# A change to a kernel

A Trainium2 kernel in raw Bass. Each change is traced through the code before it is run; then its result is given, and at the end why.

## The inputs

From the reference program:

~~~python
kernel_name = 'mk_metaformer_d2_conv_nchw256_r2_ea43e9'
~~~

The reference program's inputs, by name, type and shape:

~~~text
x: float32 [8, 128, 64, 64]
L0_conv_w1: float32 [32, 128]
L0_conv_b1: float32 [32]
L0_conv_bn_gamma: float32 [32]
L0_conv_bn_beta: float32 [32]
L0_conv_bn_mean: float32 [32]
L0_conv_bn_var: float32 [32]
L0_conv_w2: float32 [196, 32]
L0_conv_b2: float32 [196]
L0_ffn_gate_w: float32 [128, 8]
L0_ffn_gate_b: float32 [8]
L0_ffn_w1: float32 [8, 128, 512]
L0_ffn_b1: float32 [8, 512]
L0_ffn_w2: float32 [8, 512, 128]
L0_ffn_b2: float32 [8, 128]
L1_conv_weight: float32 [128, 128, 3, 3]
L1_conv_bias: float32 [128]
L1_ffn_W_gat: float32 [128, 16]
L1_ffn_att_src: float32 [4, 4]
L1_ffn_att_dst: float32 [4, 4]
L1_ffn_b_gat: float32 [16]
L1_ffn_ln_gamma: float32 [16]
L1_ffn_ln_beta: float32 [16]
L1_ffn_W1: float32 [4, 128, 256]
L1_ffn_b1: float32 [4, 256]
L1_ffn_W2: float32 [4, 256, 128]
L1_ffn_b2: float32 [4, 128]
L1_ffn_edge_index: int32 [2, 524288]
~~~

## The kernel

This version passes the check below. Parts that the changes do not touch are left out, as marked.

~~~python
from contextlib import ExitStack
import numpy as np
import concourse.bass as bass
from concourse import mybir
ALU = mybir.AluOpType
ACT = mybir.ActivationFunctionType
AX = mybir.AxisListType
F32 = mybir.dt.float32
BF16 = mybir.dt.bfloat16
I32 = mybir.dt.int32
P = 128
B, H, W = 8, 64, 64
HW = H * W
M = B * HW
TILES = HW // P
NT = 512
# ... lines 17 to 20 left out
OUT = 5
IN = OUT + KS - 1
# ... lines 23 to 30 left out
NEDGE = 16 * M
# ... lines 32 to 35 left out
COUNT1 = FE - B * COUNT0
E0, F0 = 8, 512
CAP = -(-5 * M // (4 * E0))
SLOTS = E0 * CAP
# ... lines 40 to 113 left out
class EdgeCount:
# ... lines 115 to 136 left out
    def load(self, sp, i):
        sp.dma_start(self.raw[:, 0], self.dst[:, bass.ts(i, self.C)]).then_inc(self.loaded, 16)
# ... lines 139 to 164 left out
def involution_and_routing(nc, passed, x, x1, xb, keep, edges, ln, ident, w):
    slots_all, gates_all = keep
    with ExitStack() as ctx:
        sb = lambda n, s, d: ctx.enter_context(nc.sbuf_tensor(f"a_{n}", s, d))
        sem = lambda n: ctx.enter_context(nc.semaphore(n))
        bank = [ctx.enter_context(nc.psum_tensor(f"a_bank{i}", [P, NT], F32)) for i in range(8)]
# ... lines 171 to 193 left out
        R = lambda n, d=F32: sb(n, [P, TILES, E0], d)
# ... lines 195 to 200 left out
        ln.use([bank[0][:], bank[1][:]], bank[2])
# ... lines 202 to 249 left out
        hist = EdgeCount(nc, sb, sem, dst[:, 0:B * COUNT0], counts, bank[0][:, 0:NHI], COUNT0, len(order), "cnta")
        LAG = 3
        def sums(act, i, v):
            a, (b0, b1) = v // 3, cols[v % 3]
            act.wait_ge(sum_psum, NS * i + (v + 1))
            for g in range(G):
# ... lines 256 to 259 left out
                last = nc.scalar.copy(dst, src)
# ... lines 261 to 263 left out
        def _(sp):
# ... lines 265 to 275 left out
            with sp.Fori(0, B) as i:
# ... lines 277 to 279 left out
                sp.dma_start(x1[i], xs[:]).then_inc(x1_stored, 16)
                sp.wait_ge(ln.centred, 2 * LT * i + 2 * LT)
                sp.wait_ge(x1_stored, 16 * i + 16)
                sp.sem_inc(passed, 1)
            sp.dma_start(x1[B], xs[:]).then_inc(x1_stored, 16)
            sp.wait_ge(x1_stored, 16 * (B + 1))
        @block.gpsimd
        def _(pool):
            pool.sem_inc(ht_free, 1)
            nc.gpsimd.memset(xp[:], 0.0).then_inc(setup, 1)
            ln.constants(pool)
# ... lines 291 to 301 left out
            with pool.Fori(0, B) as i:
                pool.wait_ge(ln.normed, 2 * LT * i + LT)
                for a in range(PR):
                    if a >= 2:
                        pool.wait_ge(patch_psum, NX4 * i + (PR * (a - 1) - 1) // 4 + 1)
                    pool.sem_inc(passed, 1)
                    rows = xp[:, OUT * a:OUT * a + IN]
                    nc.gpsimd.tensor_copy(
                        xq[a % 2].rearrange("p (b r c) -> p b r c", r=IN, c=IN),
                        bass.AP(tensor=rows.tensor, offset=rows.offset,
                                ap=[list(rows.ap[0]), [OUT, PR], [PI, IN], [1, IN]])).then_inc(patch_rows, 1)
# ... lines 313 to 315 left out
                pool.sem_inc(passed, 1)
                for t in range(TILES):
                    nc.gpsimd.indirect_dma_start(
                        xb, bass.IndirectOffsetOnAxis(ap=sidx[:, t:t + 1], axis=0), ht[:, t], None,
# ... lines 320 to 323 left out
        def _(pe):
            pe.wait_ge(setup, 7)
            pe.wait_ge(ln.made, 5)
            pe.wait_ge(setup_v, 5)
            pe.wait_ge(consts, 96)
            with pe.Fori(0, B) as i:
                pe.wait_ge(loaded, 16 * i + 16)
                ln.tensor(pe, xs, 2 * i)
                for t in range(LT):
                    pe.wait_ge(ln.normed, 2 * LT * i + (t + 1))
# ... lines 334 to 350 left out
                def transposed(u):
# ... lines 352 to 355 left out
                    for z in range(4 * u, min(4 * u + 4, NP)):
                        a, b = z // PR, z % PR
                        mm = nc.tensor.transpose(bank[4 + u % 2][0:KIN, (z % 4) * P:(z % 4 + 1) * P],
                                                 xq[a % 2][:, b * KIN:(b + 1) * KIN], ident[:])
# ... lines 360 to 396 left out
                ln.tensor(pe, xs, 2 * i + 1)
                pe.wait_ge(ln.normed, 2 * LT * i + 2 * LT)
                for t in range(LT):
                    if t >= 4:
                        pe.wait_ge(tok_act, LT * i + (t - 3))
                    for k in range(4):
                        mm = nc.tensor.transpose(bank[t % 4][:, k * P:(k + 1) * P],
                                                 xc[:, t * NT + k * P:t * NT + (k + 1) * P], ident[:])
# ... lines 405 to 415 left out
        def _(act):
# ... lines 417 to 420 left out
            with act.Fori(0, B) as i:
                act.wait_ge(loaded, 16 * i + 16)
                ln.scalar(act, xc, eps6, 2 * i)
# ... lines 424 to 446 left out
                ln.scalar(act, xc, eps5, 2 * i + 1)
# ... lines 448 to 454 left out
        def _(dve):
# ... lines 456 to 479 left out
            with dve.Fori(0, B) as i:
                hist.begin(dve, i)
                dve.wait_ge(loaded, 16 * i + 16)
                ln.vector(dve, xs, xc, lambda t: xp[:, 3 + 8 * t:11 + 8 * t, 3:3 + W], 2 * i)
# ... lines 484 to 493 left out
                def link(ins):
                    n[0] += 1
                    ins.then_inc(chain, 1)
                    dve.wait_ge(chain, K * i + n[0])
# ... lines 498 to 513 left out
                ln.vector(dve, xs, xc, lambda t: xc[:, t * NT:(t + 1) * NT].rearrange("p (r w) -> p r w", w=W),
# ... lines 515 to 548 left out
                nc.vector.tensor_copy(slots_all[:, bass.ts(i, TILES)], sg[:])
                nc.vector.tensor_tensor(gates_all[:, bass.ts(i, TILES)], prb[:], kept[:], ALU.mult)
# ... lines 551 to 556 left out
def experts(nc, passed, xb, yb, v, edges, ident, w):
# ... lines 558 to 560 left out
    with ExitStack() as ctx:
        sb = lambda n, s, d=F32: ctx.enter_context(nc.sbuf_tensor(f"b_{n}", s, d))
        sem = lambda n: ctx.enter_context(nc.semaphore(f"b_{n}"))
        bank = [ctx.enter_context(nc.psum_tensor(f"b_bank{i}", [P, NT], F32)) for i in range(8)]
# ... lines 565 to 575 left out
        hist = EdgeCount(nc, sb, sem, dst[:, B * COUNT0:], counts, bank[7][:, 0:NHI], COUNT1 // turns, TURN, "cntb",
# ... lines 577 to 589 left out
        yn = yb.rearrange("(n p k) d -> n p k d", p=P, k=4)
# ... lines 591 to 595 left out
        def _(sp):
# ... lines 597 to 600 left out
            with sp.Fori(0, E0 // 2) as i:
# ... lines 602 to 613 left out
                sp.sem_inc(passed, 1)
# ... lines 615 to 620 left out
        def _(pe):
            with pe.Fori(0, E0 // 2) as i:
                def turn(t):
# ... lines 624 to 626 left out
                    for k in range(4):
                        mm = nc.tensor.transpose(bank[t % 2][:, k * P:(k + 1) * P], tok[:, t % 4, k], ident[:])
# ... lines 629 to 662 left out
        def _(act):
            with act.Fori(0, E0 // 2) as i:
# ... lines 665 to 679 left out
                                             bias=b1[:, t // STEPS, f:f + 1]).then_inc(up_ready, 1)
                    if t >= 1:
                        store(act, i, t - 1)
                store(act, i, TURN - 1)
                for s in range(2):
                    act.wait_ge(y_stored[s], 16 * (TURN // 2) * i + 16 * (TURN // 2))
                    act.sem_inc(passed, 1)
        @block.vector
        def _(dve):
            hist.first(dve)
            with dve.Fori(0, E0 // 2) as i:
                hist.begin(dve, i)
                for t in range(TURN):
                    hist.make(dve, i, t)
                    if t % STEPS == 0:
                        dve.wait_ge(wload[t // STEPS], 64 * i + 64)
                    dve.wait_ge(down_psum, TURN * i + (t + 1))
                    if t >= 2:
                        dve.wait_ge(y_stored[t % 2], 16 * (TURN // 2) * i + 16 * (t // 2))
                    nc.vector.tensor_tensor(y[:, t % 2], bank[5 + t % 2][:].rearrange("p (k d) -> p k d", d=P),
                                            b2[:, t // STEPS].unsqueeze(1).broadcast_to([P, 4, P]),
                                            ALU.add).then_inc(y_ready, 1)
                hist.end(dve, i)
                for s in range(2):
                    dve.wait_ge(y_stored[s], 16 * (TURN // 2) * i + 16 * (TURN // 2))
NTL = M // P
K3 = 3
PC = W + K3 - 1
# ... lines 708 to 714 stand in the diff
        sem = lambda n: ctx.enter_context(nc.semaphore(f"c_{n}"))
        bank = [ctx.enter_context(nc.psum_tensor(f"c_bank{i}", [P, NT], F32)) for i in range(8)]
        xs = sb("xs", [P, HW])
        xc = sb("xc", [P, HW])
        xp = sb("xp", [P, PC, PC])
        yt = sb("yt", [P, TILES, P])
        yg = sb("yg", [P, TILES, P])
        yc = sb("yc", [P, TILES, P])
        mask = sb("mask", [P, TILES, P], I32)
        rl = sb("rl", [P, 2, NT])
        w9 = sb("w9", [P, K3 * K3, P])
        bias = sb("bias", [P, 1])
        wg = sb("wg", [P, HF + 2 * NH])
        att = sb("att", [P, 2, HF])
        prod = sb("prod", [P, 2, HF])
        zero = sb("zero", [P, 1])
        tr = sb("tr", [P, TILES, ROW])
        td = sb("td", [P, TILES, NH])
        sidx = sb("sidx", [P, TILES], I32)
        gate = sb("gate", [P, TILES])
        eps6 = sb("eps6", [P, 1])
        eps5 = sb("eps5", [P, 1])
        ln.use([bank[0][:], bank[1][:]], bank[2])
        RUN = 2 * B
        fidx = sb("fidx", [P, TILES], I32)
        spread = sem("spread")
        td_free = sem("td_free")
        consts, setup, setup_v = sem("consts"), sem("setup"), sem("setup_v")
        loaded = sem("loaded")
        slots_copied = sem("slots_copied")
        gathered = sem("gathered")
        clean = sem("clean")
        y_psum = sem("y_psum")
        x2_ready = sem("x2_ready")
        conv_psum = sem("conv_psum")
        conv_act = sem("conv_act")
# ... lines 751 to 756 stand in the diff
        NSTORE = 3
        block = ctx.enter_context(nc.Block())
        hn_d = hn.rearrange("(i t) p n -> i p t n", t=LT)
        rows_d = rows.rearrange("(i t p) c -> i p t c", p=P, t=TILES)
        adst_d = adst.rearrange("(i t p) c -> i p t c", p=P, t=TILES)
        @block.sync
        def _(sp):
            for dst, src in ((w9[:], w["conv"]), (bias[:], w["conv_b"]), (wg[:, 0:HF], w["gat"]),
                             (att[:, 0], w["att_src"].broadcast_to([P, HF])),
                             (att[:, 1], w["att_dst"].broadcast_to([P, HF]))):
                sp.dma_start(dst, src).then_inc(consts, 16)
            sp.dma_start(xs[:], x1[0]).then_inc(loaded, 16)
            with sp.Fori(0, B) as i:
                sp.wait_ge(x3_ready, LT * i + LT)
                sp.sem_inc(passed, 1)
                sp.dma_start(x3[i], xs[:]).then_inc(x3_stored, 16)
                sp.wait_ge(ln.centred, LT * RUN + 2 * LT * i + 2 * LT)
                sp.sem_inc(passed, 1)
                sp.wait_ge(x3_stored, 16 * i + 16)
                sp.sem_inc(passed, 1)
                sp.dma_start(xs[:], x1[i + 1]).then_inc(loaded, 16)
                sp.wait_ge(ln.normed, LT * RUN + 2 * LT * i + 2 * LT)
                sp.sem_inc(passed, 1)
                sp.dma_start(hn_d[i], xc[:].rearrange("p (t n) -> p t n", n=NT)).then_inc(stored, 16)
                sp.wait_ge(table_ready, 5 * i + 5)
                sp.sem_inc(passed, 1)
                sp.dma_start(rows_d[i], tr[:]).then_inc(stored, 16)
                sp.dma_start(adst_d[i], td[:]).then_inc(stored, 16)
                sp.wait_ge(stored, 16 * NSTORE * i + 16 * NSTORE)
                sp.sem_inc(buffers_free, 1)
            sp.wait_ge(loaded, 16 * (B + 1))
        @block.gpsimd
        def _(pool):
            for t, value in ((xp, 0.0), (eps6, 1e-6), (eps5, 1e-5), (zero, 0.0)):
                nc.gpsimd.memset(t[:], value).then_inc(setup, 1)
            def gather():
                for t in range(TILES):
                    nc.gpsimd.indirect_dma_start(yt[:, t], None, yb,
                                                 bass.IndirectOffsetOnAxis(ap=sidx[:, t:t + 1], axis=0)
# ... lines 796 to 800 left out
            with pool.Fori(0, B) as i:
                pool.wait_ge(clean, 7 * i + 2)
                pool.wait_ge(slots_copied, i + 2)
                pool.sem_inc(passed, 1)
                gather()
                pool.wait_ge(table_ready, 5 * i + 5)
                pool.sem_inc(passed, 1)
                for t in range(TILES):
                    nc.gpsimd.indirect_dma_start(v, bass.IndirectOffsetOnAxis(ap=fidx[:, t:t + 1], axis=0),
                                                 td[:, t], None, bounds_check=NEDGE - 1, oob_is_err=False
# ... lines 811 to 813 left out
            pool.wait_ge(gathered, 16 * TILES * (B + 1))
        @block.tensor
        def _(pe):
            pe.wait_ge(setup, 4)
            pe.wait_ge(consts, 80)
            pe.wait_ge(setup_v, 5)
            with pe.Fori(0, B) as i:
                pe.wait_ge(clean, 7 * i + 7)
                for t in range(LT):
                    if t >= 4:
                        pe.wait_ge(x2_ready, LT * i + (t - 3))
                    for k in range(4):
                        mm = nc.tensor.transpose(bank[t % 4][:, k * P:(k + 1) * P], yc[:, 4 * t + k], ident[:])
                    mm.then_inc(y_psum, 1)
                pe.wait_ge(x2_ready, LT * i + LT)
                ln.tensor(pe, xs, RUN + 2 * i)
                for t in range(LT):
                    pe.wait_ge(ln.normed, LT * RUN + 2 * LT * i + min(t + 2, LT))
                    if t >= 2:
                        pe.wait_ge(conv_act, LT * i + (t - 1))
                    for k in range(K3 * K3):
                        a, b = k // K3, k % K3
                        mm = nc.tensor.matmul(bank[4 + t % 2][:], w9[:, k], xp[:, 8 * t + a:8 * t + a + 8, b:b + W],
                                              start=(k == 0), stop=(k == K3 * K3 - 1))
                    mm.then_inc(conv_psum, 1)
                pe.wait_ge(x3_ready, LT * i + LT)
                ln.tensor(pe, xs, RUN + 2 * i + 1)
                pe.wait_ge(ln.normed, LT * RUN + 2 * LT * i + 2 * LT)
                C = HF + 2 * NH
                for q in range(2):
                    for t in range(TILES // 2):
                        z = q * TILES // 2 + t
                        mm = nc.tensor.matmul(bank[6 + q][:, t * C:(t + 1) * C], xc[:, z * P:(z + 1) * P], wg[:],
# ... lines 847 to 852 stand in the diff
            act.wait_ge(consts, 80)
            with act.Fori(0, B) as i:
                ln.scalar(act, xc, eps6, RUN + 2 * i)
                for t in range(LT):
                    act.wait_ge(conv_psum, LT * i + (t + 1))
                    if t >= 2:
                        act.wait_ge(x3_ready, LT * i + (t - 1))
# ... lines 860 to 865 stand in the diff
                nc.vector.tensor_copy(sidx[:], slots_all[:, bass.ts(j + 1, TILES)]).then_inc(slots_copied, 1)
                nc.vector.tensor_copy(gate[:], gates_all[:, bass.ts(j, TILES)]).then_inc(clean, 1)
            elif k == 1:
                dve.wait_ge(clean, 7 * j + 1)
                nc.vector.tensor_tensor(yg[:], yt[:], gate[:].unsqueeze(2).broadcast_to([P, TILES, P]),
                                        ALU.mult).then_inc(clean, 1)
            elif k == 2:
                dve.wait_ge(clean, 7 * j + 2)
                nc.vector.tensor_scalar(yc[:], yg[:], 1e4, -1e4, ALU.min, ALU.max).then_inc(clean, 1)
                nc.vector.tensor_scalar(mask[:], yg[:], 0.0, 0.0, ALU.mult, ALU.is_equal).then_inc(clean, 1)
            elif k == 3:
                dve.wait_ge(clean, 7 * j + 4)
                dve.sem_inc(passed, 1)
                nc.vector.copy_predicated(yc[:], mask[:], yg[:]).then_inc(clean, 1)
            elif k == 4:
                dve.wait_ge(clean, 7 * j + 5)
                nc.vector.tensor_tensor(mask[:], yg[:], yg[:], ALU.not_equal).then_inc(clean, 1)
            elif k == 5:
                dve.wait_ge(clean, 7 * j + 6)
                dve.sem_inc(passed, 1)
                nc.vector.copy_predicated(yc[:].rearrange("p a b -> p (a b)"), mask[:].rearrange("p a b -> p (a b)"),
                                          zero[:].broadcast_to([P, TILES * P])).then_inc(clean, 1)
        @block.vector
        def _(dve):
            dve.wait_ge(setup, 4)
            nc.vector.memset(gates_all[:, NTL:], 0.0)
            nc.vector.memset(slots_all[:, NTL:], 0).then_inc(setup_v, 1)
            dve.wait_ge(consts, 80)
            for k in range(2):
                nc.vector.tensor_tensor(prod[:, k], wg[:, 0:HF], att[:, k], ALU.mult).then_inc(setup_v, 1)
            dve.wait_ge(setup_v, 3)
            for k in range(2):
                nc.vector.tensor_reduce(wg[:, HF + NH * k:HF + NH * (k + 1)],
# ... lines 899 to 903 left out
            with dve.Fori(0, B) as i:
# ... lines 905 to 910 left out
                ln.vector(dve, xs, xc, lambda t: xp[:, 1 + 8 * t:9 + 8 * t, 1:1 + W], RUN + 2 * i)
# ... lines 912 to 916 left out
                ln.vector(dve, xs, xc, lambda t: xc[:, t * NT:(t + 1) * NT].rearrange("p (r w) -> p r w", w=W),
                          RUN + 2 * i + 1)
                dve.wait_ge(td_free, i + 1)
                nc.vector.tensor_copy(fidx[:], first_i[:, bass.ts(i, TILES)]).then_inc(table_ready, 1)
                for q in range(2):
                    dve.wait_ge(table_psum, 2 * i + (q + 1))
                    src = bank[6 + q][:, 0:TILES // 2 * (HF + 2 * NH)].rearrange("p (t c) -> p t c", c=HF + 2 * NH)
                    h = slice(q * TILES // 2, (q + 1) * TILES // 2)
                    nc.vector.tensor_copy(tr[:, h], src[:, :, 0:ROW]).then_inc(table_ready, 1)
                    nc.vector.tensor_copy(td[:, h], src[:, :, ROW:]).then_inc(table_ready, 1)
N = M
LF = FE.bit_length() - 1
RES = HF + 2 * NH
BIG = 1e30
def sort_edges(nc, src, dst, srcs, dsts, cont, ident):
    with ExitStack() as ctx:
        sb = lambda n, s, d=F32: ctx.enter_context(nc.sbuf_tensor(f"s_{n}", s, d))
        sem = lambda n: ctx.enter_context(nc.semaphore(f"s_{n}"))
        bank = [ctx.enter_context(nc.psum_tensor(f"s_bank{i}", [P, NT], F32)) for i in range(8)]
# ... lines 936 to 943 left out
        for k in range(1, LF + LP + 1):
            if k >= LF:
                steps.append(("sign", k, 0))
            if k > LF:
                steps.append(("turn", 0, 0))
                steps += [("rows", k, j - LF) for j in range(k - 1, LF - 1, -1)]
                steps.append(("turn", 1, 0))
            steps += [("both" if k < LF else "rows", k, j) for j in range(min(k, LF) - 1, -1, -1)]
# ... lines 952 to 980 left out
        def _(pe):
            for t, (back, a) in enumerate(turns):
                pe.wait_ge(turn_in, t + 1)
                for q in range(NTURN):
                    if t:
                        pe.wait_ge((turn_act, turn_dve)[q % 2], (NTURN // 2) * (t - 1) + q // 2 + 1)
                    for z in range(4):
# ... lines 988 to 990 left out
                        mm = nc.tensor.transpose(bank[q][:, z * P:(z + 1) * P], blk, ident[:])
                    mm.then_inc(turn_psum, 1)
        @block.scalar
        def _(act):
            for t in range(len(turns)):
                for q in range(0, NTURN, 2):
                    act.wait_ge(turn_psum, NTURN * t + q + 1)
                    nc.scalar.copy(bank_dst(t, q), bank[q][:].rearrange("p (b q) -> p b q", b=4)
                                   ).then_inc(turn_act, 1)
        @block.vector
        def _(dve):
# ... lines 1002 to 1017 left out
            for kind, k, j in steps:
# ... lines 1019 to 1037 left out
                elif kind == "rows":
# ... lines 1039 to 1063 left out
def node_ranges(nc, counts, ends, endtab, ident):
    last_i, first_i, has = ends
    with ExitStack() as ctx:
        sb = lambda n, s, d=F32: ctx.enter_context(nc.sbuf_tensor(f"h_{n}", s, d))
        sem = lambda n: ctx.enter_context(nc.semaphore(f"h_{n}"))
        ps = [ctx.enter_context(nc.psum_tensor(f"h_ps{i}", [P, NT], F32)) for i in range(2)]
        cum, tot = sb("cum", [P, NTL]), sb("tot", [P, NTL])
        endc, tmp = sb("endc", [P, NTL]), sb("tmp", [P, NTL])
# ... lines 1072 to 1090 left out
        def _(pe):
            pe.wait_ge(made, 3)
            nc.tensor.matmul(ps[0][:, 0:NTL], lower[:], counts[:], start=True, stop=True)
            nc.tensor.matmul(ps[0][:, NTL:2 * NTL], ones[:], counts[:], start=True, stop=True).then_inc(sums, 1)
            pe.wait_ge(chain, 4)
            for q in range(2):
                mm = nc.tensor.transpose(ps[1][:, q * P:(q + 1) * P], endc[:, q * P:(q + 1) * P], ident[:])
            mm.then_inc(sums, 1)
        @block.vector
        def _(dve):
            n = [0]
            def link(ins):
                n[0] += 1
                ins.then_inc(chain, 1)
                dve.wait_ge(chain, n[0])
            dve.wait_ge(sums, 1)
            link(nc.vector.tensor_copy(tot[:], ps[0][:, NTL:2 * NTL]))
            link(nc.vector.tensor_tensor_scan(cum[:], tot[:], tot[:], 0.0, ALU.add, ALU.bypass))
            link(nc.vector.tensor_tensor(cum[:], cum[:], tot[:], ALU.subtract))
            link(nc.vector.tensor_tensor(endc[:], cum[:], ps[0][:, 0:NTL], ALU.add))
            link(nc.vector.tensor_scalar(has[:], counts[:], 1.0, None, ALU.min))
            link(nc.vector.tensor_scalar(tmp[:], endc[:], -1.0, 0.0, ALU.add, ALU.max))
            link(nc.vector.tensor_copy(last_i[:, 0:NTL], tmp[:]))
            link(nc.vector.tensor_tensor(cum[:], endc[:], counts[:], ALU.subtract))
            link(nc.vector.tensor_scalar(tmp[:], has[:], -2.0 * NEDGE, 2.0 * NEDGE, ALU.mult, ALU.add))
            link(nc.vector.tensor_tensor(cum[:], cum[:], tmp[:], ALU.add))
            link(nc.vector.tensor_copy(first_i[:], cum[:]))
# ... lines 1118 to 1121 left out
def partition_starts(nc, adst, dsts, v):
    with ExitStack() as ctx:
        d0 = ctx.enter_context(nc.sbuf_tensor("v_d0", [P, 1], I32))
        a0 = ctx.enter_context(nc.sbuf_tensor("v_a0", [P, NH], F32))
# ... lines 1126 to 1134 left out
        def _(pool):
            pool.wait_ge(loaded, 16)
            nc.gpsimd.indirect_dma_start(a0[:], None, adst, bass.IndirectOffsetOnAxis(ap=d0[:], axis=0)
                                         ).then_inc(got, 16)
COMP = HF + NH
class Chain:
    def __init__(self, eng, sem, base=0):
        self.eng, self.sem, self.base, self.n = eng, sem, base, 0
# ... lines 1143 to 1149 left out
def edge_states(nc, passed, rows, srcs, cont, v, res, hn, ys, w):
# ... lines 1151 to 1153 left out
    with ExitStack() as ctx:
        sb = lambda n, s, d=F32: ctx.enter_context(nc.sbuf_tensor(f"e_{n}", s, d))
        sem = lambda n: ctx.enter_context(nc.semaphore(f"e_{n}"))
# ... lines 1157 to 1159 left out
        vd = sb("vd", [P, 2, U, NH])
        row = sb("row", [P, 2, U, ROW])
        neg = sb("neg", [P, U])
        dst = sb("dst", [P, 1 + U, NH])
        mx = sb("mx", [P, 1 + U, NH])
        score = sb("score", [P, U, NH])
        lrel = sb("lrel", [P, U, NH])
        dx = sb("dx", [P, 2, U, NH])
        ex = sb("ex", [P, 2, U, NH])
        msg = sb("msg", [P, U, NH, NE])
# ... lines 1170 to 1177 left out
        bank = [ctx.enter_context(nc.psum_tensor(f"e_bank{i}", [P, NT], F32)) for i in range(8)]
# ... lines 1179 to 1193 left out
        res_c = res.rearrange("(p n u) c -> n p u c", p=P, u=U)
        block = ctx.enter_context(nc.Block())
        @block.sync
        def _(sp):
# ... lines 1198 to 1206 left out
            for s in range(2):
                sp.dma_start(h[:, s], hn[s]).then_inc(h_loaded[s], 16)
            with sp.Fori(0, TURNS - 1) as i:
                for s in range(2):
                    flags(i, s)
                for s in range(2):
                    sp.wait_ge(up_psum, NF1 * TURN * i + NF1 * STEP * (s + 1))
                    sp.sem_inc(passed, 1)
                    sp.dma_start(h[:, s], hn[2 * i + 2 + s]).then_inc(h_loaded[s], 16)
# ... lines 1216 to 1244 left out
        def _(act):
# ... lines 1246 to 1249 left out
            with act.Fori(0, TURNS) as i:
# ... lines 1251 to 1257 left out
                for s in range(2):
# ... lines 1259 to 1268 left out
                    act.dma_start(ys[2 * i + s], y[:, s]).then_inc(y_stored[s], 16)
# ... lines 1270 to 1277 left out
        def _(pool):
            pool.sem_inc(rows_free, 2)
            with pool.Fori(0, TURNS) as i:
                for s in range(2):
                    pool.wait_ge(rows_free, 2 * i + s + 1)
                    pool.wait_ge(idx_ready, 2 * i + s + 1)
                    pool.sem_inc(passed, 1)
                    for u in range(U):
                        nc.gpsimd.indirect_dma_start(row[:, s, u], None, rows,
                                                     bass.IndirectOffsetOnAxis(ap=idx[:, s, u:u + 1], axis=0)
# ... lines 1288 to 1291 left out
        def _(dve):
# ... lines 1293 to 1302 left out
            with dve.Fori(0, TURNS) as i:
                for s in range(2):
# ... lines 1305 to 1310 left out
                    for h in range(NH):
# ... lines 1312 to 1316 left out
                    nc.vector.tensor_copy(idx[:, s], allidx[:, bass.ds((2 * i + s + 2) * U, U)]
                                          ).then_inc(idx_ready, 1)
                    link(nc.vector.tensor_tensor(score[:], row[:, s, :, HF:], dst[:, 1:], ALU.add))
                    link(nc.vector.scalar_tensor_tensor(out=lrel[:], in0=score[:], scalar=0.2, in1=score[:],
                                                        op0=ALU.mult, op1=ALU.max))
                    for h in range(NH):
# ... lines 1323 to 1325 left out
                    link(nc.vector.tensor_tensor(dx[:, 0], mx[:, 0:U], neg[:].unsqueeze(2).broadcast_to([P, U, NH]),
# ... lines 1327 to 1332 left out
                    link(nc.vector.tensor_tensor(msg[:], row[:, s, :, 0:HF].rearrange("p u (h e) -> p u h e", e=NE),
                                                 ex[:, 1].unsqueeze(3).broadcast_to([P, U, NH, NE]), ALU.mult))
                    dve.sem_inc(rows_free, 1)
                    for c in range(COMP):
                        h = c // NE if c < HF else c - HF
                        add = msg[:, :, c // NE, c % NE] if c < HF else ex[:, 1, :, h]
# ... lines 1339 to 1345 left out
def join_partitions(nc, res, dsts, endtab, ident):
    with ExitStack() as ctx:
        sb = lambda n, s, d=F32: ctx.enter_context(nc.sbuf_tensor(f"j_{n}", s, d))
        sem = lambda n: ctx.enter_context(nc.semaphore(f"j_{n}"))
        ps = ctx.enter_context(nc.psum_tensor("j_ps", [P, NT], F32))
        pb = ctx.enter_context(nc.psum_tensor("j_pb", [P, NT], F32))
        ends = sb("ends", [P, RES])
# ... lines 1353 to 1357 left out
        x3 = sb("x3", [P, 3, COMP])
# ... lines 1359 to 1373 left out
        def _(sp):
            slow = dict(allow_slow_non_contiguous=True)
            sp.dma_start(ends[:], res.rearrange("(p f) c -> p f c", p=P)[:, FE - 1]).then_inc(loaded, 16)
# ... lines 1377 to 1381 left out
        def _(pool):
# ... lines 1383 to 1385 left out
            nc.gpsimd.indirect_dma_start(place[:], None, endtab, bass.IndirectOffsetOnAxis(ap=gi[:, 0:1], axis=0)
                                         ).then_inc(got, 16)
            pool.wait_ge(asked, 2)
            nc.gpsimd.indirect_dma_start(rr[:], None, res, bass.IndirectOffsetOnAxis(ap=gi[:, 0:1], axis=0)
                                         ).then_inc(got, 16)
            pool.wait_ge(asked, 3)
            nc.gpsimd.indirect_dma_start(res, bass.IndirectOffsetOnAxis(ap=gi[:, 1:2], axis=0), new[:], None,
# ... lines 1393 to 1395 left out
        def _(pe):
            pe.wait_ge(made, 2)
            pe.wait_ge(exps, 1)
            for k in range(3):
                mm = nc.tensor.transpose(ps[0:COMP, k * P:(k + 1) * P], x3[:, k], ident[:])
            mm.then_inc(turned, 1)
            pe.wait_ge(exps, 3)
            nc.tensor.transpose(pb[:, 0:COMP], xc[:, 0:P], ident[0:COMP, 0:COMP])
            nc.tensor.transpose(pb[:, COMP:2 * COMP], mc[:, 0:P], ident[0:COMP, 0:COMP]).then_inc(turned, 1)
# ... lines 1405 to 1411 left out
        def _(dve):
# ... lines 1413 to 1418 left out
            nc.vector.tensor_copy(x3[:, 0], ends[:, 0:COMP])
            nc.vector.tensor_copy(by_head(x3[:, 1, 0:HF]), ends[:, COMP:].unsqueeze(2).broadcast_to([P, NH, NE]))
            nc.vector.tensor_copy(x3[:, 1, HF:], ends[:, COMP:])
            nc.vector.tensor_copy(x3[:, 2], df[:, 0:1].broadcast_to([P, COMP])).then_inc(exps, 1)
# ... lines 1423 to 1431 left out
            link(nc.vector.tensor_tensor(dx[:, 0], dx[:, 0], mc[:, 1:], ALU.subtract))
            nc.vector.tensor_tensor(dx[:, 1], t3[:, 1], mc[:, 1:], ALU.subtract).then_inc(exps, 1)
            dve.wait_ge(exped, 1)
            link(nc.vector.tensor_tensor(dx[:, 1], dx[:, 1], t3[:, 0], ALU.mult))
            nc.vector.tensor_tensor_scan(xc[:, 1:], dx[:, 0], dx[:, 1], 0.0, ALU.mult, ALU.add).then_inc(exps, 1)
            dve.wait_ge(got, 16)
            link(nc.vector.tensor_copy(pf[:, 0:1], place[:]))
            link(nc.vector.tensor_copy(pf[:, 1:2], first[:]))
            link(nc.vector.tensor_scalar(pf[:, 0:1], pf[:, 0:1], -1.0, None, ALU.add))
            nc.vector.tensor_copy(gi[:, 0:1], pf[:, 0:1]).then_inc(asked, 1)
            link(nc.vector.tensor_tensor(pf[:, 1:2], pf[:, 0:1], pf[:, 1:2], ALU.subtract))
            link(nc.vector.tensor_scalar(pf[:, 1:2], pf[:, 1:2], float(FE), None, ALU.is_lt))
            link(nc.vector.tensor_tensor(pf[:, 2:3], df[:, 1:2], df[:, 2:3], ALU.is_equal))
            link(nc.vector.tensor_tensor(pf[:, 1:2], pf[:, 1:2], pf[:, 2:3], ALU.mult))
            link(nc.vector.tensor_scalar(pf[:, 1:2], pf[:, 1:2], -2.0 * NEDGE, 2.0 * NEDGE, ALU.mult, ALU.add))
            link(nc.vector.tensor_tensor(pf[:, 0:1], pf[:, 0:1], pf[:, 1:2], ALU.add))
            nc.vector.tensor_copy(gi[:, 1:2], pf[:, 0:1])
            dve.wait_ge(turned, 2)
            link(nc.vector.tensor_copy(fr[:], pb[:, 0:2 * COMP].rearrange("p (k c) -> p k c", k=2)))
            dve.wait_ge(got, 32)
            nc.vector.tensor_copy(by_head(d2[:, 0, 0:HF]), rr[:, COMP:].unsqueeze(2).broadcast_to([P, NH, NE]))
            link(nc.vector.tensor_copy(d2[:, 0, HF:], rr[:, COMP:]))
            link(nc.vector.tensor_tensor(mn[:], d2[:, 0], fr[:, 1], ALU.max))
            link(nc.vector.tensor_tensor(d2[:, 0], d2[:, 0], mn[:], ALU.subtract))
            nc.vector.tensor_tensor(d2[:, 1], fr[:, 1], mn[:], ALU.subtract).then_inc(exps, 1)
            dve.wait_ge(exped, 2)
            link(nc.vector.tensor_tensor(new[:, 0:COMP], rr[:, 0:COMP], d2[:, 0], ALU.mult))
            link(nc.vector.tensor_tensor(d2[:, 1], d2[:, 1], fr[:, 0], ALU.mult))
# ... lines 1460 to 1466 stand in the diff
    GT = max(GROUPS) * TILES
    with ExitStack() as ctx:
        sb = lambda n, s, d=F32: ctx.enter_context(nc.sbuf_tensor(f"f_{n}", s, d))
        sem = lambda n: ctx.enter_context(nc.semaphore(f"f_{n}"))
        wide = [ctx.enter_context(nc.psum_tensor(f"f_wide{i}", [P, 2, NT], F32)) for i in range(2)]
        bank = [ctx.enter_context(nc.psum_tensor(f"f_bank{i}", [P, NT], F32)) for i in range(2)]
        xo = sb("xo", [P, 2, HW])
        ye = sb("ye", [P, RING, NE, NT])
        prod = sb("prod", [P, 2, NE, NT])
        acc = sb("acc", [P, 2, 2, NT])
        gt = sb("gt", [P, 2, K1, P])
        pick = sb("pick", [P, LT, NE])
# ... lines 1479 to 1486 stand in the diff
        es_, mh_, mn_, d0_, d1_, den_ = (F4(n) for n in ("es", "mh", "mn", "d0", "d1", "den"))
        agg_ = sb("agg", [P, GT, HF])
# ... lines 1489 to 1495 stand in the diff
        gates_ready, gates_psum, gates_turned = sem("gates_ready"), sem("gates_psum"), sem("gates_turned")
        spread, scaled = sem("spread"), sem("scaled")
        halved, summed = sem("halved"), sem("summed")
        out_ready = sem("out_ready")
        stored = [sem(f"stored{s}") for s in range(2)]
        STEPS = B * LT
        first = [sum(GROUPS[:k]) for k in range(len(GROUPS))]
        group_of = [k for k, size in enumerate(GROUPS) for _ in range(size)]
# ... lines 1504 to 1511 stand in the diff
                if r >= RING:
                    sp.wait_ge(scaled, 2 * (r - RING + 1))
                sp.dma_start(ye[:, r % RING], ys[r]).then_inc(y_loaded[r % RING], 16)
        @block.gpsimd
        def _(pool):
            nc.gpsimd.iota(e4[:], pattern=[[1, NE]], base=-NE, channel_multiplier=0,
                           allow_small_or_imprecise_dtypes=True).then_inc(made, 1)
            for n in range(B):
                if n >= AHEAD:
                    pool.wait_ge(out_ready, LT * (n - AHEAD + 1))
                for t in range(n * TILES, (n + 1) * TILES):
                    nc.gpsimd.indirect_dma_start(st[:, t], None, res,
                                                 bass.IndirectOffsetOnAxis(ap=last_i[:, t:t + 1], axis=0)
                                                 ).then_inc(got[group_of[n]], 16)
            for k, size in enumerate(GROUPS):
                pool.wait_ge(got[k], 16 * TILES * size)
        @block.tensor
        def _(pe):
            def gates(n):
                pe.wait_ge(gates_ready, group_of[n] + 1)
                if n >= 2:
                    pe.wait_ge(gates_turned, n - 1)
                nc.tensor.transpose(bank[n % 2][:, 0:P], g[:, n * TILES:(n + 1) * TILES].rearrange(
                    "p t e -> p (t e)"), ident[:]).then_inc(gates_psum, 1)
            def share(r):
                n, t = divmod(r, LT)
                if t == 0:
# ... lines 1539 to 1547 left out
            for r in range(STEPS):
                n, t = divmod(r, LT)
                if t == 0:
                    gates(n)
                share(r)
        @block.scalar
        def _(act):
            def load(n):
                act.dma_start(xo[:, n % 2], x3[n]).then_inc(x_loaded[n % 2], 16)
            def gates(k):
# ... lines 1558 to 1576 left out
            for n in range(B):
                if n in first:
                    gates(group_of[n])
                    turned(n)
                if n and n + 1 < B:
                    act.wait_ge(stored[(n - 1) % 2], 16 * ((n - 1) // 2 + 1))
                    load(n + 1)
                if n + 1 < B and n + 1 not in first:
# ... lines 1585 to 1587 left out
            for s in range(2):
                act.wait_ge(stored[s], 16 * (B // 2))
        @block.vector
        def _(dve):
            tt, ts = nc.vector.tensor_tensor, nc.vector.tensor_scalar
            heads = lambda a: a.rearrange("p t (h e) -> p t h e", e=NE)
            link = Chain(dve, chain)
            def scale(r, h):
                dve.wait_ge(spread, 2 * r + h + 1)
                if h == 0:
                    dve.wait_ge(y_loaded[r % RING], 16 * (r // RING + 1))
                    if r >= 2:
                        dve.wait_ge(halved, r - 1)
                tt(prod[:, r % 2, 2 * h:2 * h + 2], ye[:, r % RING, 2 * h:2 * h + 2], wide[h][:],
                   ALU.mult).then_inc(scaled, 1)
            def halve(r):
                dve.wait_ge(scaled, 2 * r + 2)
                if r >= 2:
                    dve.wait_ge(out_ready, r - 1)
                tt(acc[:, r % 2], prod[:, r % 2, 0:2], prod[:, r % 2, 2:4], ALU.add).then_inc(halved, 1)
            def whole(r):
                dve.wait_ge(halved, r + 1)
                tt(acc[:, r % 2, 0], acc[:, r % 2, 0], acc[:, r % 2, 1], ALU.add).then_inc(summed, 1)
            def out(r):
                n, t = divmod(r, LT)
                dve.wait_ge(summed, r + 1)
                if t == 0:
                    dve.wait_ge(x_loaded[n % 2], 16 * (n // 2 + 1))
                c = slice(t * NT, (t + 1) * NT)
                tt(xo[:, n % 2, c], xo[:, n % 2, c], acc[:, r % 2, 0], ALU.add).then_inc(out_ready, 1)
            def node_gates(k):
                T = GROUPS[k] * TILES
                c = slice(first[k] * TILES, (first[k] + GROUPS[k]) * TILES)
                es, mh, mn, d0, d1, den, agg, tmp, hb, mean, var, m1, m2, i1 = (
                    a[:, 0:T] for a in (es_, mh_, mn_, d0_, d1_, den_, agg_, tmp_, hb_, mean_, var_, m1_, m2_, i1_))
                A4, A16 = [P, T, NH], [P, T, HF]
                per_node = lambda a, s=A4: a.unsqueeze(2).broadcast_to(s)
# ... lines 1625 to 1631 stand in the diff
                link(tt(mh, st[:, c, COMP:], per_node(hs), ALU.mult))
                link(tt(mh, mh, per_node(hb), ALU.add))
                link(tt(mn, mh, es, ALU.max))
                link(tt(d0, mh, mn, ALU.subtract))
                tt(d1, es, mn, ALU.subtract).then_inc(asks, 1)
                dve.wait_ge(exped, 3 * k + 1)
                link(tt(den, st[:, c, HF:COMP], d0, ALU.mult))
                link(tt(den, den, d1, ALU.add))
# ... lines 1640 to 1646 stand in the diff
                link(nc.vector.tensor_reduce(mean, agg, AX.X, ALU.add))
                link(ts(mean, mean, 1.0 / HF, None, ALU.mult))
                link(tt(agg, agg, per_node(mean, A16), ALU.subtract))
                link(tt(tmp, agg, agg, ALU.mult))
                link(nc.vector.tensor_reduce(var, tmp, AX.X, ALU.add))
                ts(var, var, 1.0 / HF, 1e-5, ALU.mult, ALU.add).then_inc(asks, 1)
                dve.wait_ge(exped, 3 * k + 2)
                link(nc.vector.reciprocal(var, var))
                link(tt(agg, agg, per_node(var, A16), ALU.mult))
                link(tt(agg, agg, by_feature(1), ALU.mult))
                link(tt(agg, agg, by_feature(2), ALU.add))
                link(nc.vector.tensor_reduce(es, agg.rearrange("p t (h e) -> p t e h", e=NE), AX.X, ALU.add))
                link(ts(es, es, 1.0 / NH, None, ALU.mult))
                be = e4[:].unsqueeze(1).broadcast_to(A4)
                def top(scores, best, hot):
                    link(nc.vector.tensor_reduce(best, scores, AX.X, ALU.max))
                    link(tt(hot, scores, per_node(best), ALU.is_equal))
                    link(tt(hot, hot, be, ALU.mult))
                    link(nc.vector.tensor_reduce(i1, hot, AX.X, ALU.min))
                    link(tt(hot, be, per_node(i1), ALU.is_equal))
                top(es, m1, d0)
                link(nc.vector.scalar_tensor_tensor(out=mh, in0=d0, scalar=-BIG, in1=es, op0=ALU.mult, op1=ALU.add))
                top(mh, m2, d1)
                tt(m2, m2, m1, ALU.subtract).then_inc(asks, 1)
                dve.wait_ge(exped, 3 * k + 3)
                link(ts(m1, m2, 1.0, None, ALU.add))
                link(nc.vector.reciprocal(m1, m1))
                link(tt(m2, m2, m1, ALU.mult))
                link(tt(d0, d0, per_node(m1), ALU.mult))
                link(tt(d1, d1, per_node(m2), ALU.mult))
                tt(g[:, c], d0, d1, ALU.add).then_inc(gates_ready, 1)
            dve.wait_ge(made, 1)
            nc.vector.tensor_reduce(pick[:], ident[:].rearrange("p (r k e) -> p r e k", r=LT, e=NE), AX.X,
# ... lines 1680 to 1686 stand in the diff
                begin, end = first[k] * LT, (first[k] + size) * LT
                for r in range(begin, end + 1):
                    if r < end:
                        scale(r, 0)
                    if r > begin:
                        whole(r - 1)
                    if r < end:
                        scale(r, 1)
                    if r > begin:
                        out(r - 1)
                    if r < end:
                        halve(r)
def metaformer(nc, x, y, w):
    scratch = lambda n, s, d=F32: nc.dram_tensor(n, s, d, kind="Internal").ap()
    x1, x3 = scratch("x1_dram", (B + 1, P, HW)), scratch("x3_dram", (B, P, HW))
    hn = scratch("hn_dram", (B * LT, P, NT))
    ys = scratch("ys_dram", (B * LT, P, NE, NT))
    xb, yb = scratch("xb_dram", (SLOTS, P)), scratch("yb_dram", (SLOTS, P))
    rows, adst = scratch("rows_dram", (M, ROW)), scratch("adst_dram", (M, NH))
    srcs, dsts = scratch("srcs_dram", (P, FE), I32), scratch("dsts_dram", (P, FE), I32)
    cont = scratch("cont_dram", (P, FE))
    endtab = scratch("endtab_dram", (N, 1), I32)
    v = scratch("v_dram", (NEDGE, NH))
    res = scratch("res_dram", (NEDGE, RES))
    with ExitStack() as ctx:
        keep = lambda n, s, d: ctx.enter_context(nc.sbuf_tensor(f"keep_{n}", s, d))
        ln = LayerNorm(nc, keep, lambda n: ctx.enter_context(nc.semaphore(n)), "ln")
        made = ctx.enter_context(nc.semaphore("ident_made"))
        ident = keep("ident", [P, P], F32)
        with nc.Block() as block:
            @block.gpsimd
            def _(pool):
                nc.gpsimd.memset(ident[:], 0.0).then_inc(made, 1)
                pool.wait_ge(made, 1)
                nc.gpsimd.affine_select(out=ident[:], in_=ident[:], compare_op=ALU.not_equal, fill=1.0, base=0,
                                        pattern=[[-1, P]], channel_multiplier=1).then_inc(made, 1)
                pool.wait_ge(made, 2)
        slots = keep("slots", [P, NTL + 2 * TILES], I32)
        gates0 = keep("gates0", [P, NTL + TILES], F32)
        counts = keep("counts", [P, NTL], F32)
        passed = ctx.enter_context(nc.semaphore("passed"))
        sort_sems = sort_edges(nc, w["src"], w["dst"], srcs, dsts, cont, ident)
        with nc.Block() as block:
            @block.sync
            def _(sp):
                for handle in sort_sems:
                    sp.sem_clear(handle)
        involution_and_routing(nc, passed, x, x1, xb, (slots, gates0), (w["dst"], counts), ln, ident, w["involution"])
        experts(nc, passed, xb, yb, v, (w["dst"], counts), ident, w["experts"])
# ... lines 1736 to 1747 stand in the diff
    a = {n: np.asarray(v) for n, v in inputs.items()}
    l0, l1, f0, f1 = (lambda n, k=k: a[k + n] for k in ("L0_conv_", "L1_conv_", "L0_ffn_", "L1_ffn_"))
    row = lambda v: v.reshape(1, -1)
    weights = {
        "involution": {"w1t": l0("w1").T, "w2t": l0("w2").T, "b2": row(l0("b2")),
                       "bn": np.stack([l0(n) for n in ("b1", "bn_gamma", "bn_beta", "bn_mean", "bn_var")], axis=1),
                       "gate_w": f0("gate_w"), "gate_b": row(f0("gate_b"))},
        "experts": {"w1": f0("w1"), "w2": f0("w2"), "b1": f0("b1").reshape(E0, F0 // P, P).transpose(0, 2, 1),
                    "b2": f0("b2").reshape(E0, 1, P)},
        "conv": {"conv": l1("weight").transpose(1, 2, 3, 0).reshape(P, K3 * K3, P),
                 "conv_b": l1("bias").reshape(P, 1), "gat": f1("W_gat"),
                 "att_src": row(f1("att_src")), "att_dst": row(f1("att_dst"))},
        "gates": {n: row(f1(n)) for n in ("b_gat", "ln_gamma", "ln_beta")},
        "gelu": {"w1": f1("W1"), "w2": f1("W2"), "b1": f1("b1").reshape(NE, 2, P).transpose(2, 0, 1),
                 "b2": f1("b2").T},
    }
    nc = bacc.Bacc("TRN2", target_bir_lowering=False, num_devices=1)
    arrays = {}
    def put(name, v):
        arrays[name] = np.ascontiguousarray(v)
        return nc.dram_tensor(name, arrays[name].shape, mybir.dt.from_np(arrays[name].dtype),
                              kind="ExternalInput").ap()
    w = {stage: {n: put(f"in_{stage}_{n}", v) for n, v in group.items()} for stage, group in weights.items()}
    edges = f1("edge_index").astype(np.int32)
    w["src"], w["dst"] = put("in_src", edges[0].reshape(P, FE)), put("in_dst", edges[1].reshape(P, FE))
    x = put("in_x", a["x"].reshape(B, P, HW))
    y = nc.dram_tensor("out_y", (B, P, HW), F32, kind="ExternalOutput").ap()
    metaformer(nc, x, y, w)
    r = run_bass_kernel_spmd(nc, [arrays], core_ids=[0])
    return r.results[0]["out_y"].reshape(B, P, H, W)
~~~

## The check

Each version is built for the chip and then run in the instruction-level simulator with its race detector on. The run must end, and the outputs must be finite and agree with the reference within bounds. A version can fail by a data race, a semaphore race, a deadlock, NaN or inf, wrong values, a read of memory that it has not written, or a refusal by the build. The simulator fills memory that was never written with NaN and refuses most reads of bytes that still belong to an earlier tile. The race detector takes semaphore waits and drains, with what follows from them, as order. Queue order serves between TensorE's matmuls and transposes, except in the row-tile case below; on another engine it does not order a compute instruction's write after an earlier compute instruction's read, whatever the distance. It also counts as data races, when nothing orders them, two engines on one PSUM bank and 32-partition quadrant, reads included; two matmuls from different row tiles of one tiling mode into one bank and quadrant; and two Pool instructions in which different Q7 cores both read or both write the same 16 partitions, the cores being counted from each operand's start partition. A wait on an engine's compute instruction covers its earlier compute instructions. Most reads of SBUF or PSUM bytes last written under another tensor's name are refused, padding included.

## Change 1, to the kernel above

~~~diff
--- before.py
+++ after.py
@@ -708,7 +708,7 @@
 NH, NE = 4, 4
 HF = NH * NE
 ROW = HF + NH
-def combine_and_conv(nc, passed, x1, yb, x3, hn, rows, adst, v, first_i, keep, ln, ident, w):
+def combine_and_conv(nc, passed, x1, yb, x3, hn, rows, adst, v, first_i, keep, tables, ln, ident, w):
     slots_all, gates_all = keep
     with ExitStack() as ctx:
         sb = lambda n, s, d=F32: ctx.enter_context(nc.sbuf_tensor(f"c_{n}", s, d))
@@ -751,6 +751,7 @@
         x3_ready = sem("x3_ready")
         table_psum = sem("table_psum")
         table_ready = sem("table_ready")
+        table_kept = sem("table_kept")
         x3_stored = sem("x3_stored")
         stored = sem("stored")
         buffers_free = sem("buffers_free")
@@ -847,6 +848,7 @@
                                               start=True, stop=True)
                     mm.then_inc(table_psum, 1)
                 pe.wait_ge(table_ready, 5 * i + 5)
+                pe.wait_ge(table_kept, 2 * i + 2)
         @block.scalar
         def _(act):
             act.wait_ge(setup, 4)
@@ -860,6 +862,11 @@
                     nc.scalar.activation(rl[:, t % 2], bank[4 + t % 2][:], ACT.Relu,
                                          bias=bias[:]).then_inc(conv_act, 1)
                 ln.scalar(act, xc, eps5, RUN + 2 * i + 1)
+                for q in range(2):
+                    act.wait_ge(table_psum, 2 * i + (q + 1))
+                    nc.scalar.copy(tables[:, bass.ds(i * TILES + q * (TILES // 2), TILES // 2)],
+                                   bank[6 + q][:, 0:TILES // 2 * (HF + 2 * NH)].rearrange(
+                                       "p (t c) -> p t c", c=HF + 2 * NH)).then_inc(table_kept, 1)
         def clean_step(dve, j, k):
             if k == 0:
                 dve.wait_ge(gathered, 16 * TILES * j + 16 * TILES)
@@ -1460,7 +1467,7 @@
             link(nc.vector.tensor_tensor(new[:, 0:COMP], new[:, 0:COMP], d2[:, 1], ALU.add))
             nc.vector.tensor_copy(new[:, COMP:], mn[:, HF:COMP]).then_inc(asked, 1)
 GROUPS = (1, 2, 2, 2, 1)
-def gates_and_output(nc, passed, x3, ys, y, res, rows, adst, ends, ident, w):
+def gates_and_output(nc, passed, x3, ys, y, res, tables, ends, ident, w):
     last_i, _, has = ends
     RING = 6
     AHEAD = 3
@@ -1479,8 +1486,6 @@
         part = sb("part", [P, K1])
         g = sb("g", [P, B * TILES, NE])
         st = sb("st", [P, B * TILES, RES])
-        tr = sb("tr", [P, B * TILES, ROW])
-        td = sb("td", [P, B * TILES, NH])
         par = sb("par", [P, 3, HF])
         e4 = sb("e4", [P, NE])
         F4 = lambda n: sb(n, [P, GT, NH])
@@ -1489,7 +1494,6 @@
         tmp_ = sb("tmp", [P, GT, HF])
         hb_, mean_, var_, m1_, m2_, i1_ = (sb(n, [P, GT]) for n in ("hb", "mean", "var", "m1", "m2", "i1"))
         made, consts, chain, asks, exped = (sem(n) for n in ("made", "consts", "chain", "asks", "exped"))
-        t_loaded = sem("tables_loaded")
         got = [sem(f"got{k}") for k in range(len(GROUPS))]
         x_loaded = [sem(f"image_loaded{s}") for s in range(2)]
         y_loaded = [sem(f"experts_loaded{s}") for s in range(RING)]
@@ -1504,8 +1508,6 @@
         block = ctx.enter_context(nc.Block())
         @block.sync
         def _(sp):
-            sp.dma_start(tr[:], rows.rearrange("(t p) c -> p t c", p=P)).then_inc(t_loaded, 16)
-            sp.dma_start(td[:], adst.rearrange("(t p) c -> p t c", p=P)).then_inc(t_loaded, 16)
             for k, n in enumerate(("b_gat", "ln_gamma", "ln_beta")):
                 sp.dma_start(par[:, k], w[n].broadcast_to([P, HF])).then_inc(consts, 16)
             for r in range(STEPS):
@@ -1625,7 +1627,7 @@
                 bh = lambda a: a.unsqueeze(3).broadcast_to([P, T, NH, NE])
                 by_feature = lambda j: par[:, j].unsqueeze(1).broadcast_to(A16)
                 hs = has[:, c]
-                link(tt(es, tr[:, c, HF:], td[:, c], ALU.add))
+                link(tt(es, tables[:, c, HF:ROW], tables[:, c, ROW:], ALU.add))
                 link(nc.vector.scalar_tensor_tensor(out=es, in0=es, scalar=0.2, in1=es, op0=ALU.mult, op1=ALU.max))
                 link(ts(hb, hs, BIG, -BIG, ALU.mult, ALU.add))
                 dve.wait_ge(got[k], 16 * T)
@@ -1640,7 +1642,7 @@
                 link(ts(den, den, 1e-16, None, ALU.add))
                 link(nc.vector.reciprocal(den, den))
                 link(tt(heads(agg), heads(st[:, c, 0:HF]), bh(d0), ALU.mult))
-                link(tt(heads(tmp), heads(tr[:, c, 0:HF]), bh(d1), ALU.mult))
+                link(tt(heads(tmp), heads(tables[:, c, 0:HF]), bh(d1), ALU.mult))
                 link(tt(agg, agg, tmp, ALU.add))
                 link(tt(heads(agg), heads(agg), bh(den), ALU.mult))
                 link(tt(agg, agg, by_feature(0), ALU.add))
@@ -1680,7 +1682,6 @@
                                     ALU.add).then_inc(made, 1)
             nc.vector.tensor_reduce(part[:], ident[:].rearrange("p (r k e) -> p k r e", r=LT, e=NE), AX.XY,
                                     ALU.add).then_inc(made, 1)
-            dve.wait_ge(t_loaded, 32)
             dve.wait_ge(consts, 48)
             for k, size in enumerate(GROUPS):
                 node_gates(k)
@@ -1736,12 +1737,13 @@
         last_i, first_i = keep("last_i", [P, NTL + 2 * TILES], I32), keep("first_i", [P, NTL], I32)
         has = keep("has", [P, NTL], F32)
         node_ranges(nc, counts, (last_i, first_i, has), endtab, ident)
-        combine_and_conv(nc, passed, x1, yb, x3, hn, rows, adst, v, first_i, (slots, gates0), ln, ident,
+        tables = keep("tables", [P, NTL, HF + 2 * NH], F32)
+        combine_and_conv(nc, passed, x1, yb, x3, hn, rows, adst, v, first_i, (slots, gates0), tables, ln, ident,
                          w["conv"])
         partition_starts(nc, adst, dsts, v)
         edge_states(nc, passed, rows, srcs, cont, v, res, hn, ys, w["gelu"])
         join_partitions(nc, res, dsts, endtab, ident)
-        gates_and_output(nc, passed, x3, ys, y, res, rows, adst, (last_i, first_i, has), ident, w["gates"])
+        gates_and_output(nc, passed, x3, ys, y, res, tables, (last_i, first_i, has), ident, w["gates"])
 def kernel(**inputs):
     import concourse.bacc as bacc
     from concourse.bass_utils import run_bass_kernel_spmd
~~~

### Trace

1. The diff, hunk by hunk.
- Hunk 1: `combine_and_conv` takes a new argument `tables`.
- Hunk 2: new semaphore `table_kept`.
- Hunk 3: TensorE gains `pe.wait_ge(table_kept, 2 * i + 2)` at the end of each trip.
- Hunk 4: ScalarE gains two copies per trip from `bank[6 + q]` into `tables`, each after `act.wait_ge(table_psum, 2 * i + (q + 1))`, each incrementing `table_kept` by 1.
- Hunk 5: `gates_and_output` takes `tables` in place of `rows, adst`.
- Hunk 6: SBUF tensors `f_tr` and `f_td` go.
- Hunk 7: semaphore `t_loaded` goes.
- Hunk 8: the two SP loads into `tr` and `td` go.
- Hunks 9 and 10: VectorE reads `tables[:, c, HF:ROW]`, `tables[:, c, ROW:]` and `tables[:, c, 0:HF]`.
- Hunk 11: `dve.wait_ge(t_loaded, 32)` goes.
- Hunk 12: `tables = keep("tables", [P, NTL, HF + 2 * NH], F32)`, passed to both functions.

2. Constants. `HW` = 4096, `TILES` = 32, `NTL` = 32768 / 128 = 256, `HF` = 16, `NH` = 4, `ROW` = 20, `C` = 24. The definition of `LT` is left out; `t * NT:(t + 1) * NT` over `xc` of width 4096 gives 8. Each of banks 6 and 7 holds 16 × 24 = 384 fp32 columns, inside the 512 of a bank.

3. Shapes and legality of the new copy. The source is `bank[6 + q][:, 0:384]` seen as [128, 16, 24]. The destination `tables[:, bass.ds(i * 32 + q * 16, 16)]` is [128, 16, 24]. Trip 0 writes tiles 0–15 and 16–31, trip 4 writes 128–143 and 144–159, trip 7 writes 224–239 and 240–255. All 256 tiles are written once, under the name `keep_tables`. ScalarE reading fp32 from PSUM and writing fp32 to SBUF is an allowed operand pair. The offset is an expression of the loop register `i`, evaluated on ScalarE's own `act.Fori`; dim 0 stays the full 128 partitions.

4. Does the copy read finished matmul results? TensorE runs 16 matmuls into `bank[6 + q]` and attaches `mm.then_inc(table_psum, 1)` to the last. `table_psum` reaches 1 and 2 in trip 0, 9 and 10 in trip 4, 15 and 16 in trip 7. ScalarE waits for 2i + 1 and 2i + 2, the same values. Matmuls complete in program order, so the increment on the last covers the other fifteen. TensorE's write is ordered before ScalarE's read.

5. Can the next trip's matmuls overwrite a bank that ScalarE still reads? `table_kept` gains 2 per trip from one engine only. TensorE waits for 2 in trip 0, 10 in trip 4, 16 in trip 7, before it loops back. The added line `pe.wait_ge(table_kept, 2 * i + 2)` closes this.

6. Is there a cycle of waits? ScalarE reaches the new lines after `ln.scalar(act, xc, eps5, RUN + 2 * i + 1)`. TensorE passes `pe.wait_ge(ln.normed, ...)` and issues the table matmuls, which wait on nothing that ScalarE does after that call. ScalarE then copies and raises `table_kept`, which releases TensorE. ScalarE's next `ln.scalar` belongs to trip i + 1 and is issued after the copies. No printed wait depends on a later instruction of its own waiter.

7. Who else touches banks 6 and 7 in the same window? VectorE keeps its loop unchanged:
`dve.wait_ge(table_psum, 2 * i + (q + 1))`, then
`nc.vector.tensor_copy(tr[:, h], src[:, :, 0:ROW]).then_inc(table_ready, 1)` and
`nc.vector.tensor_copy(td[:, h], src[:, :, ROW:]).then_inc(table_ready, 1)`,
with `src` taken from `bank[6 + q][:, 0:384]` on all 128 partitions. ScalarE's copy reads the same bank on all 128 partitions, so all four quadrants are shared.

8. Does anything order these two readers? In trip 0, q = 0, both engines are released by `table_psum` ≥ 1.
- ScalarE's only wait before its copy is on `table_psum`. It never waits on `table_ready`.
- VectorE's waits before its copies are `dve.wait_ge(td_free, i + 1)` and the one on `table_psum`. It never waits on `table_kept`.
- Through TensorE: the increment to 1 precedes both reads, and TensorE's waits on `table_ready` ≥ 5 and `table_kept` ≥ 2 follow both reads. Neither puts one read before the other.
- Through `td_free`: the increments stand in lines left out. A value of 1 is needed in trip 0, and no line of the diff makes any engine other than TensorE depend on `table_kept`; TensorE does so only after `table_ready` ≥ 5, which needs VectorE's copies to have finished.
- Through `ln`: ScalarE's `ln.scalar` and VectorE's `ln.vector` calls of step `RUN + 1` stand before both reads, so any wait inside them is met by instructions issued before the reads. A VectorE instruction from before its bank reads cannot order ScalarE after those reads, and the converse holds too.
For q = 1 both are released by `table_psum` ≥ 2, with the same gap on bank 7. Trips 4 and 7 repeat it at 9, 10 and 15, 16.

9. Does it matter that both only read? The Trainium skill, "PSUM — Partial Sum Buffer", states that two different engines on one bank and quadrant at once raise a collision error, a ScalarE read against a VectorE read included, and that colliding readers mostly get wrong data. The check counts two engines on one bank and quadrant as a data race, reads included, and takes only waits and drains as order. Step 8 found no such order, so the pair on bank 6 in trip 0 is unordered on every schedule.

10. The moved reads in `gates_and_output`. `(t p) c -> p t c` over `rows` gave tile index t = 32i + local tile, as written through `rows_d` with `(i t p)`. `tables` uses the same index. Columns 0:16, 16:20 and 20:24 of `tables` match the old `tr[..., 0:HF]`, `tr[..., HF:]` and `td`. The values agree.

11. The removed wait. `t_loaded` guarded only the two removed loads; `dve.wait_ge(consts, 48)` remains for `par`. VectorE's later reads of `tables` follow ScalarE's last copy through TensorE's final wait for `table_kept` = 16 and then across three stages. What a block boundary orders is not in the printed lines, and the verdict does not rest on it.

12. Space. `tables` adds 256 × 24 × 4 = 24,576 bytes per partition from `combine_and_conv` onward. In that stage `xs`, `xc`, `yt`, `yg`, `yc` and `mask` take 16,384 each (98,304), `xp` 66 × 66 × 4 = 17,424, `rl` 4,096, `w9` 4,608, `tr` and `td` 3,072: about 127.5 KB, 152 KB with `tables`, plus about 7 KB of printed kept tensors. That is well below roughly 208 KiB, with `LayerNorm`'s buffers unseen. `gates_and_output` drops 20,480 + 4,096 = 24,576 bytes and gains the same. The allocations of `edge_states` are partly left out, so its total cannot be formed.

13. Weighing. Shapes, indices, semaphore counts and the TensorE-to-ScalarE ordering hold. A refusal for space in `edge_states` would come first but is only possible and is not shown by the printed lines. The unordered ScalarE and VectorE reads of bank 6, then bank 7, are certain from trip 0 of `combine_and_conv`, ahead of any use of `tables`. The forecast is a data race in the form of a PSUM bank conflict.

Verdict before the run: it fails with a data race (chance of passing: 4 in 100).

### Result

The version failed with a data race.

~~~text
PsumBankConflict: PSUM bank conflict (core 0): Activation READ(c_bank6) and the earlier DVE READ(c_bank6) both use PSUM bank 6, partitions 0-31, and nothing orders them: the earlier instruction is DVE instruction #9820 and engine Activation is only synchronized with DVE instructions through #9817.
Prior Instruction I-13724 : DVE TensorCopy out=[dt.float32@c_td_set:[[128, 128], [1, 64]]] in=[dt.float32@c_bank6_set+20:[[512, 128], [24, 16], [1, 4]]]  update:S[c_table_ready]++1
Current Instruction I-13440 : ACT TensorCopy out=[dt.float32@keep_tables_set:R[Activation_tmp_13447][[6144, 128], [1, 384]]] in=[dt.float32@c_bank6_set:[[512, 128], [1, 384]]]  update:S[c_table_kept]++1
~~~

## Trying a fix

Step 8 found it: ScalarE's copy into `keep_tables` and VectorE's `td` copy #9820 both read `c_bank6`, while ScalarE is synchronized only through #9817. The repair makes ScalarE wait for `table_ready`, raised by that copy to 5i + 3, and 5i + 5 for bank 7.

~~~diff
--- before.py
+++ after.py
@@ -864,5 +864,5 @@
                 ln.scalar(act, xc, eps5, RUN + 2 * i + 1)
                 for q in range(2):
-                    act.wait_ge(table_psum, 2 * i + (q + 1))
+                    act.wait_ge(table_ready, 5 * i + 2 * q + 3)
                     nc.scalar.copy(tables[:, bass.ds(i * TILES + q * (TILES // 2), TILES // 2)],
                                    bank[6 + q][:, 0:TILES // 2 * (HF + 2 * NH)].rearrange(
~~~

VectorE raises `table_ready` once for `fidx` and twice per bank, so 5i + 3 and 5i + 5 cover both reads of each bank, and through them the matmuls. TensorE still waits for `table_kept` before overwriting. Later increments follow the counted ones on VectorE, and its printed waits there need no ScalarE copy, so no deadlock is expected. Space is unchanged. The remaining risk is a fault in a later stage that this one hid. Chance of passing: 90 in 100.

The patched version passed the check.

The run confirms that waiting for `table_ready` orders each ScalarE copy after VectorE's two copies of the same bank, with no second fault behind it; the patched version was not run on a chip. It cures the fault and keeps the whole change. It gives up ScalarE reading bank 7 while VectorE still reads bank 6. A VectorE wait on `table_kept` before its copies is another place to mend, untested.

## Why change 1 failed

The check forbids unordered use of one PSUM bank and quadrant by two engines, reads included. The Trainium skill, "PSUM — Partial Sum Buffer", reports a collision error and mostly wrong read data when such reads overlap, so a chip would be harmed whenever they do. Before the change VectorE was the only reader of these banks there, and `table_psum` and `table_ready` ordered it against TensorE.

The trace in hindsight. Step 8 decided it by showing that `table_psum` releases both readers with no wait between them; step 9 supplied the rule.

Step 8 leaned on left-out code for the `td_free` increments and the `ln` calls, and step 2 inferred `LT` = 8. The message bears step 8 out. It does not name the trip, so trip 0 is likely, not shown.

The patched version keeps `tables` and leaves `t_loaded` out, and it passed. That settles the space doubt over `edge_states` (steps 12 and 13) and, for the check, the cross-stage ordering left open in step 11.

To carry over. When a change adds a read or write of a PSUM bank on another engine, list the other engines' reads and writes in the bank's same 32-partition quadrants. Check that waits or drains, directly or through a third engine, order each pair. A shared wait on the matmul's semaphore releases both together and does not order one against the other.
